# A change to a kernel

A Trainium2 kernel in raw Bass. Each change is traced through the code before it is run; then its result is given, and at the end why.

## The inputs

The reference program's inputs, by name, type and shape:

~~~text
x: float32 [16, 256, 256]
ctx_1024: float32 [16, 120, 256]
L0_attn_norm1_w: float32 [256]
L0_attn_norm2_w: float32 [256]
L0_attn_conv_w: float32 [256, 4]
L0_attn_conv_b: float32 [256]
L0_attn_wq: float32 [256, 256]
L0_attn_wk: float32 [256, 256]
L0_attn_wv: float32 [256, 256]
L0_attn_wb: float32 [256, 16]
L0_attn_wa: float32 [256, 16]
L0_attn_wo: float32 [256, 256]
L0_attn_wg: float32 [256, 691]
L0_attn_wu: float32 [256, 691]
L0_attn_wd: float32 [691, 256]
L0_xattn_Wq: float32 [256, 256]
L0_xattn_bq: float32 [256]
L0_xattn_Wk: float32 [256, 256]
L0_xattn_bk: float32 [256]
L0_xattn_Wv: float32 [256, 256]
L0_xattn_bv: float32 [256]
L0_xattn_Wo: float32 [256, 256]
L0_xattn_bo: float32 [256]
L0_ffn_Wr: float32 [256, 8]
L0_ffn_br: float32 [8]
L0_ffn_W1: float32 [8, 256, 1024]
L0_ffn_b1: float32 [8, 1024]
L0_ffn_W2: float32 [8, 1024, 512]
L0_ffn_b2: float32 [8, 512]
L0_ffn_W3: float32 [8, 512, 256]
L0_ffn_b3: float32 [8, 256]
~~~

## The kernel

This version passes the check below. Parts that the changes do not touch are left out, as marked.

~~~python
import math
from contextlib import ExitStack
from functools import partial
import concourse.bass as bass
from concourse import mybir
F32 = mybir.dt.float32
I32 = mybir.dt.int32
U32 = mybir.dt.uint32
ALU = mybir.AluOpType
ACT = mybir.ActivationFunctionType
AX = mybir.AxisListType.X
P = 128
NB, T, D = 16, 256, 256
G = D // P
J = T // P
JB, TB = J, P
PT = P // 2
PARTS = T // PT
U = NB // (G * P // PT)
NU = PARTS * U
XS = 3
R, Q, V, KN, KB = 8, 4, 4, 4, 2
CHUNKS = TB // R
EARLY = 4
H, HD = 16, 16
# ... lines 26 to 71 left out
def scan_state(arena, bank, sem):
    s = {n: shaped(arena(math.prod(dims)), dims) for n, dims in (
        ("q", (2, HD, TB)), ("k", (2, HD, TB)),
        ("vo", (2, HD, TB)),
        ("gate", (JB, 2, 3, TB)),
        ("S", (2, R, HD, HD)),
        ("sk", (2, V, HD, HD + 1)),
        ("so", (2, Q, HD, HD)),
        ("rq", (2, TB)),
        ("qn", (2, R, HD)),
        ("w", (2, HD)))}
    sizes = (2 * KN * HD, 2 * 2 * R, HD * HD)
    s["kn"], s["scale"], s["outer"] = (
        shaped(bank[:, sum(sizes[:i]):sum(sizes[:i + 1])], dims) for i, dims in enumerate(((2, KN, HD), (2, 2, R), (HD, HD))))
    s["spare"] = bank[:, sum(sizes):]
    s["flat"] = s["sk"].rearrange("p h n v d -> p (h n v d)")
    for n in ("scale_done", "qn_done", "kn_done", "v_done", "sk_done", "w_done", "outer_done", "S_done"):
        s[n] = sem("s_" + n)
    for n in ("S_read", "o_fold", "o_done", "o_out"):
        s[n] = [sem(f"s_{n}{h}") for h in range(2)]
# ... lines 92 to 94 left out
def scaled(s, which, u, n):
    return s["scale"][:, :, which, u % R:u % R + n].rearrange("p h (t o) -> p h t o", o=1).to_broadcast([P, 2, n, HD])
# ... lines 97 to 99 left out
def next_values(nc, s, jb, t, u, n):
    nc.vector.tensor_tensor(s["sk"][:, :, u % V:u % V + n, :, HD], s["in"][jb]["vo"][:, :, :, bass.ds(t, n)].rearrange("p h d t -> p h t d"),
# ... lines 102 to 107 left out
def state_product(nc, dve, s, jb, c, u, h):
    n = (c + jb * CHUNKS) * (2 * R) + (2 * u + h + 1)
    dve.wait_ge(s["S_done"], n)
    if h == 0 and u == 0 and isinstance(c, int) and c == 0:
        dve.wait_ge(s["kn_done"], jb * (TB // KB) + 1)
    nc.vector.tensor_tensor(s["sk"][:, h, u % V, :, 0:HD], s["S"][:, h, (u - 1) % R], s["kn"][:, h, u % KN:u % KN + 1].to_broadcast([P, HD, HD]),
                            ALU.mult).then_inc(s["sk_done"], 1)
def state_weights(nc, dve, s, jb, c, u, h):
# ... lines 116 to 120 left out
    nc.vector.tensor_reduce(s["w"][:, h], s["sk"][:, h, u % V], AX, ALU.add).then_inc(s["w_done"], 1)
def state_outer(nc, dve, s, jb, c, u, h):
# ... lines 123 to 127 left out
    nc.vector.tensor_tensor(s["outer"][:], s["w"][:, h].rearrange("p (v o) -> p v o", o=1).to_broadcast([P, HD, HD]),
                            s["kn"][:, h, u % KN:u % KN + 1].to_broadcast([P, HD, HD]), ALU.mult).then_inc(s["outer_done"], 1)
# ... lines 130 to 162 left out
def next_queries(nc, s, jb, c):
    x, now = s["in"][jb], bass.ds(c * R, R)
    nc.gpsimd.tensor_tensor(s["qn"][:], x["q"][:, :, :, now].rearrange("p h d t -> p h t d"),
                            x["rq"][:, :, now].rearrange("p h (t o) -> p h t o", o=1).to_broadcast([P, 2, R, HD]),
                            ALU.mult).then_inc(s["qn_done"], 1)
def read_out(nc, pool, s, jb, c, z, h):
    g = c + jb * CHUNKS
    done = g * (R // Q) + z
    vo, now = s["in"][jb]["vo"], bass.ds(c * R + z * Q, Q)
# ... lines 172 to 177 left out
    nc.gpsimd.tensor_tensor(x, s["S"][:, h, z * Q:(z + 1) * Q],
                            s["qn"][:, h, z * Q:(z + 1) * Q].rearrange("p t (o d) -> p t o d", o=1).to_broadcast([P, Q, HD, HD]),
                            ALU.mult).then_inc(s["S_read"][h], 1)
    pool.wait_ge(s["S_read"][h], done + 3)
    for f, half in enumerate((8, 4, 2)):
        nc.gpsimd.tensor_tensor(x[:, :, :, 0:half], x[:, :, :, 0:half], x[:, :, :, half:2 * half], ALU.add).then_inc(s["o_fold"][h], 1)
        pool.wait_ge(s["o_fold"][h], done * 3 + (f + 1))
    nc.gpsimd.tensor_tensor(vo[:, h, :, now].rearrange("p v t -> p t v"), x[:, :, :, 0], x[:, :, :, 1],
                            ALU.add).then_inc(s["o_done"][h], 1)
def store_o(sp, s, k, jb, vo, h):
    sp.wait_ge(s["o_done"][h], 1 + (jb + 1) * (TB // Q))
    sp.dma_start(k["o"][jb, h * (NB // 4):(h + 1) * (NB // 4)].rearrange("m g q (h d) t -> (m g q h) d t", d=HD), vo[:, h]).then_inc(s["o_out"][h], 16)
def front_and_scan(nc, sem, w, k, s, arena):
    ident = k["ident"]
    with ExitStack() as ctx:
        sb = lambda n, shape, d=F32: ctx.enter_context(nc.sbuf_tensor("f_" + n, shape, d))
        ps = lambda n, shape: ctx.enter_context(nc.psum_tensor("f_" + n, shape, F32))
        wqkv = sb("wqkv", [P, 3, G, D])
        wba = sb("wba", [P, G, 48])
        n1 = sb("n1", [P, G])
        cw, cb = sb("cw", [P, G, KC]), sb("cb", [P, G])
        xt = sb("xt", [P, XS, 2, D])
        ss, ms, rstd = (sb(n, [P, XS, 2]) for n in ("ss", "ms", "rstd"))
        xn = sb("xn", [P, 2, 2, D])
        xT = sb("xT", [P, 2, G, 4, PT + KC - 1])
        tail = sb("tail", [P, 2, U, G, 4, KC - 1])
        acc = sb("acc", [P, G, 4, PT])
        wkv = sb("wkv", [P, 4 * D])
# ... lines 206 to 212 stand in the diff
        squares = shaped(arena(HD * TB), (HD, TB))
        lens, roots = shaped(arena(4 * TB), (2, 2, TB)), sb("roots", [P, 2, 2, TB])
        alpha_bias, len_eps, tiny = (sb(n, [P, 1]) for n in ("alpha_bias", "len_eps", "tiny"))
        gain, share = sb("gain", [P, 2, TB]), sb("share", [P, 2, TB])
        wk, wv = (wkv[:, i * G * D:(i + 1) * G * D].rearrange("p (g n) -> p g n", g=G) for i in range(2))
        bk, bkp = sb("bk", [P, G]), sb("bkp", [P, G, 2])
        bv, ones = sb("bv", [1, D]), sb("ones", [1, CTX])
        number, bit, parity = sb("number", [P, 1], I32), sb("bit", [P, 1], I32), sb("parity", [P, 2])
        ct, cT = shaped(acc[0:CTX].rearrange("c g b t -> c (g b t)"), (2, D)), sb("cT", [P, 2, G, CTX])
        kE = shaped(arena(2 * G * 2 * CTX), (2, G, 2, CTX))
        vP = sb("vP", [CTX, 2, H // 2, 2, 2 * HD])
        pT = ps("pT", [P, G, 4, PT])
        pp = ps("pp", [P, 4, G, 2 * TB])
        pa = ps("pa", [P, G, 2 * TB])
        squared = ps("squared", [P, 2, D])
        pc = pp[:, 0, :, 0:CTX]
        pk = pa[:, :, 0:CTX]
        pv = pp[:, 1, 0]
        small_in, w_in, zeroed, set_up, kv_in, taps_done, prepared = (
            sem("f_" + n) for n in ("small_in", "w_in", "zeroed", "set_up", "kv_in", "taps_done", "prepared"))
        BIT, ODD, EVEN, NORM1, BIAS_K = 1, 2, 3, 4, 4 + G
# ... lines 234 to 240 stand in the diff
        raw_in = {n: [sem(f"f_raw_in_{n}{h}") for h in range(2)] for n in "kqv"}
        gate_in = [sem(f"f_gate_in{h}") for h in range(2)]
        gate_done, both_done, share_done, sq_done, fold_done, root_done, rn_done = (
            sem("f_" + n) for n in ("gate_done", "both_done", "share_done", "sq_done", "fold_done", "root_done", "rn_done"))
        lens_done = sem("f_lens_done")
        summed = lambda p, i: (p - 2) * 2 + i + 1
        GAIN, ROOT = 1, 2
        INVERSE, QUERIES, SCALED = 1, 2, 3
        SHARE, SIGNED = 1, 2
        rooted = lambda p, what: 2 * p + what
        inverted = lambda p, what: 3 * p + what
        shared = lambda p, what: 2 * p + what
        cT_done, cT_out, k_done, v_done, kE_done, vP_done = (
            sem("f_" + n) for n in ("cT_done", "cT_out", "k_done", "v_done", "kE_done", "vP_done"))
        NSMALL, NW = 4, 5
# ... lines 256 to 261 stand in the diff
            eng.wait_ge(evac_done, n * 4 + 4)
            for i in range(2):
# ... lines 264 to 270 stand in the diff
                part, u, s = n // U, n % U, n % XS
                if n >= XS:
                    sp.wait_ge(xn_done, (n - XS + 1) * 2)
                for q in range(2):
                    sp.dma_start(xt[q * PT:(q + 1) * PT, s], w["x"].rearrange("(u a q) (j t) f -> j u q t a f", u=U, a=2, j=PARTS)[part, u, q]).then_inc(x_in[s], 16)
            def load_weights():
                for i, name in enumerate(("L0_attn_wq", "L0_attn_wk", "L0_attn_wv")):
                    sp.dma_start(wqkv[:, i], w[name].rearrange("(g p) n -> p g n", p=P)).then_inc(w_in, 16)
                sp.wait_ge(set_up, 1)
                with nc.allow_non_contiguous_dma(reason="small vectors"):
                    sp.dma_start(wba[:, :, 0:H], w["L0_attn_wb"].rearrange("(g p) n -> p g n", p=P)).then_inc(w_in, 16)
                    sp.dma_start(wba[:, :, 32:32 + H], w["L0_attn_wa"].rearrange("(g p) n -> p g n", p=P)).then_inc(w_in, 16)
                    sp.wait_ge(small_in, 16 * NSMALL)
                    sp.dma_start(bk[:], column(w["L0_xattn_bk"])).then_inc(small_in, 16)
                    sp.dma_start(bv[:], row(w["L0_xattn_bv"], 1)).then_inc(small_in, 16)
            def load_raw(part, h, some=range(4)):
                units = U * part + U // 2 * (h + 1)
# ... lines 288 to 297 stand in the diff
                        sp.wait_ge(out[i], 16 * units)
                        sp.dma_start(dst[:, h, :, now], k["qkv"][i, rows].rearrange("u a g q (h d) t -> (u a g q h) d t", d=HD)).then_inc(raw_in[name][h], 16)
            for n in range(U):
                load_rows(n)
                if n == 1:
                    load_weights()
            for h in range(2):
                load_raw(0, h)
            for n in range(U, NU):
                load_rows(n)
                if n in (2 * U + 1, 2 * U + 2):
                    load_raw(1, n - 2 * U - 1)
            sp.wait_ge(conv_done, NU * TAPS)
            for t, name in ((wk, "Wk"), (wv, "Wv")):
                sp.dma_start(t, w["L0_xattn_" + name].rearrange("(g p) n -> p g n", p=P)).then_inc(kv_in, 16)
            def contexts(a, b, c):
                if a:
                    n, slot, m = a
                    if since(n, 2):
                        sp.wait_ge(cT_done, n - 1)
                    sp.dma_start(ct[:, slot], w["ctx_1024"][bass.ds(n, 1)].rearrange("o c f -> c (o f)")).then_inc(ct_in[slot], 16)
                if c:
                    n, slot, m = c
                    sp.wait_ge(kE_done, (n + 1) * 2 * G)
                    sp.dma_start(k["kE"][bass.ds(n, 1)].rearrange("o p x -> p (o x)"), kE[:, slot].rearrange("p g a c -> p (g a c)")).then_inc(kv_out[slot], 16)
                    sp.wait_ge(vP_done, (n + 1) * 2)
                    sp.dma_start(k["vP"][bass.ds(n, 1)].rearrange("o p x -> p (o x)"), vP[:, slot].rearrange("c h a d -> c (h a d)")).then_inc(kv_out[slot], 16)
            later = {1 + i: (2 + i // 4 % 2, i // 8, range(i % 4, i % 4 + 1)) for i in range(16)}
            for step in range(NB + 2):
                contexts(*((n, n % 2, n // 2) if 0 <= n < NB else None for n in (step, step - 1, step - 2)))
                if step in later:
                    load_raw(*later[step])
# ... lines 330 to 336 left out
            for h in range(2):
                store_o(sp, s, k, 0, vo, h)
        @block.gpsimd
        def _(pool):
            nc.gpsimd.memset(wba[:], 0.0).then_inc(set_up, 1)
            nc.gpsimd.memset(ident[:], 0.0).then_inc(zeroed, 1)
# ... lines 343 to 354 left out
            nc.gpsimd.affine_select(out=ident[:], in_=ident[:], compare_op=ALU.not_equal, fill=1.0, base=0,
                                    pattern=[[-1, P]], channel_multiplier=1).then_inc(set_up, 1)
            pool.wait_ge(set_up, SETUPS)
            def inverse_rms(n, slot):
                pool.wait_ge(ss_done, n * 2 + 2)
                nc.gpsimd.tensor_tensor(ms[:, slot], ss[:, slot], k["eps"][:, 0], ALU.add).then_inc(rstd_done, 1)
                pool.wait_ge(rstd_done, n * 2 + 1)
                nc.gpsimd.tensor_tensor(rstd[:, slot], ms[:, slot], k["exponent"][:], ALU.pow).then_inc(rstd_done, 1)
            for step in range(U + 3):
                if step < U:
# ... lines 365 to 378 left out
            def chunk(c, units={}):
                for z in range(R // Q):
                    outputs(c, z)
                    if z in units:
                        n, slot = units[z]
                        inverse_rms(n, slot % XS)
            for c in range(3):
                chunk(c, {z: (U + c * 2 + z, U + c * 2 + z) for z in range(2)})
# ... lines 387 to 396 left out
        def _(dve):
            dve.wait_ge(set_up, SETUPS)
            nc.vector.tensor_scalar(bit[:], number[:], HD.bit_length() - 1, 1, ALU.logical_shift_right, ALU.bitwise_and).then_inc(prepared, 1)
# ... lines 400 to 402 left out
            nc.vector.tensor_scalar(parity[:, 0:1], parity[:, 1:2], -1.0, 1.0, ALU.mult, ALU.add).then_inc(prepared, 1)
            dve.wait_ge(small_in, 16 * NSMALL)
            nc.vector.tensor_scalar(n1[:], n1[:], float(D) ** 0.5, None, ALU.mult).then_inc(prepared, 1)
            def step(a, b):
                if b:
                    n, slot, m = b
# ... lines 409 to 411 left out
                    for c in range(KC):
                        for g in range(G):
                            src = xT[:, slot, g, :, c:c + PT]
                            if c == 0:
                                ins = nc.vector.tensor_scalar(acc[:, g], src, cw[:, g, 0:1], cb[:, g:g + 1], ALU.mult, ALU.add)
                            else:
                                dve.wait_ge(conv_done, n * TAPS + ((c - 1) * G + g + 1))
                                ins = nc.vector.scalar_tensor_tensor(acc[:, g], src, cw[:, g, c:c + 1], acc[:, g], ALU.mult, ALU.add)
                            ins.then_inc(conv_done, 1)
                if a:
                    n, slot, m = a
                    dve.wait_ge(rstd_done, n * 2 + 2)
                    if since(n, 2):
                        dve.wait_ge(T_done, n - 1)
                    for q in range(2):
                        nc.vector.tensor_scalar(xn[:, slot, q], xt[:, n % XS, q], rstd[:, n % XS, q:q + 1], None, ALU.mult).then_inc(xn_done, 1)
            def lengths(some, h):
                p = some * 2 + h
                jb, now, n = spans[some]
                def gates():
                    dve.wait_ge(gate_done, 2 * (p + 1))
                    beta, alpha = (s["gate"][:, jb, h, 1 + i, now] for i in range(2))
                    if some:
                        dve.wait_ge(share_done, shared(p - 2, SIGNED))
                    nc.vector.tensor_tensor(gain[:, h, 0:n], beta, alpha, ALU.mult).then_inc(both_done, 1)
                def shares():
                    beta = s["gate"][:, jb, h, 1, now]
                    dve.wait_ge(root_done, rooted(p, GAIN))
                    nc.vector.reciprocal(share[:, h, 0:n], gain[:, h, 0:n]).then_inc(share_done, 1)
                    dve.wait_ge(share_done, shared(p, SHARE))
                    nc.vector.scalar_tensor_tensor(beta, beta, -1.0, share[:, h, 0:n], ALU.mult, ALU.mult).then_inc(share_done, 1)
# ... lines 443 to 453 stand in the diff
                    dve.wait_ge(root_done, rooted(p, ROOT))
                    nc.vector.reciprocal(key_scale, roots[:, h, 0, 0:n]).then_inc(rn_done, 1)
                    nc.vector.reciprocal(s["in"][jb]["rq"][:, h, now], roots[:, h, 1, 0:n]).then_inc(rn_done, 1)
                    dve.wait_ge(rn_done, inverted(p, INVERSE))
                    nc.vector.tensor_tensor(key_scale, key_scale, gain[:, h, 0:n], ALU.mult).then_inc(rn_done, 1)
                return (gates, inverse, shares) if some else (partial(sums, 0), partial(sums, 1), gates, inverse, shares)
            def ready(some, parts):
                for h in range(2):
                    dve.wait_ge(raw_in["k"][h], 16 * parts)
                    dve.wait_ge(raw_in["v"][h], 16 * parts)
                dve.wait_ge(share_done, shared(2 * some + 1, SIGNED))
                dve.wait_ge(rn_done, inverted(2 * some + 1, SCALED))
            def with_lengths(some, c, places, last=False):
                parts = [*lengths(some, 0), *lengths(some, 1)]
                for u in range(2 * R):
                    scan_step(nc, dve, s, 0, c + u // R, u % R, last=last and u >= R)
                    if u in places:
                        parts[places.index(u)]()
            for n in range(U + 1):
                step((n, n % 2, n // 2) if n < U else None, (n - 1, (n - 1) % 2, (n - 1) // 2) if n else None)
            dve.wait_ge(small_in, 16 * (NSMALL + 2))
# ... lines 475 to 495 left out
            dve.wait_ge(s["S_done"], 2 + 2 * TB)
# ... lines 497 to 501 left out
        def _(act):
# ... lines 503 to 509 left out
            def squares_of(n):
# ... lines 511 to 513 left out
                for q in range(2):
                    nc.scalar.activation(squared[:, q], xt[:, n % XS, q], ACT.Square, accum_out=ss[:, n % XS, q:q + 1]).then_inc(ss_done, 1)
            def step(a, b, c):
                if c is not None:
                    projected(c, 0)
                if a is not None and a >= U:
                    n, slot = a, a % 2
                    act.wait_ge(rstd_done, n * 2 + 2)
                    act.wait_ge(T_done, n - 1)
                    for q in range(2):
                        nc.scalar.activation(xn[:, slot, q], xt[:, n % XS, q], ACT.Copy, scale=rstd[:, n % XS, q:q + 1]).then_inc(xn_done, 1)
                if a is not None and a + 1 < (U if a < U else NU):
                    squares_of(a + 1)
                if b is not None:
                    n, slot = b, b % 2
# ... lines 529 to 531 left out
                    if n >= U:
                        for g in range(G):
                            nc.scalar.activation(xc[:, slot, g].rearrange("p b t -> p (b t)"), pa[:, g], ACT.Silu, bias=cb[:, g:g + 1]).then_inc(xc_done, 1)
                    else:
                        nc.scalar.activation(xc[:, slot], acc[:], ACT.Silu).then_inc(xc_done, 1)
                if c is not None:
                    projected(c, 1)
                if a is not None:
                    n, slot = a, a % 2
                    act.wait_ge(T_done, n + 1)
                    if n >= 2:
                        act.wait_ge(conv_done, (n - 1) * TAPS)
                    if n >= U:
                        nc.scalar.activation(xT[:, slot, :, :, 0:KC - 1], tail[:, (n // U + 1) % 2, n % U], ACT.Copy)
                    for g in range(G):
                        nc.scalar.activation(xT[:, slot, g, :, KC - 1:], pT[:, g], ACT.Copy, scale=n1[:, g:g + 1]).then_inc(xT_done, 1)
                        if n < NU - U:
                            nc.scalar.activation(tail[:, n // U % 2, n % U, g], pT[:, g, :, PT - KC + 1:], ACT.Copy, scale=n1[:, g:g + 1]).then_inc(tail_done, 1)
                if c is not None:
                    projected(c, 2)
                    gates(c)
            def projected(n, i):
                act.wait_ge(proj_done, n * 4 + (i + 1))
                if n >= 1:
                    act.wait_ge(out[i], n * 16)
                nc.scalar.activation(st[:, i].rearrange("p a g x -> p g a x"), pp[:, i].rearrange("p g (a x) -> p g a x", a=2), ACT.Copy).then_inc(evac_done, 1)
                act.wait_ge(evac_done, n * 4 + (i + 1))
                act.dma_start(k["qkv"][i, n].rearrange("a g q p t -> p (a g q) t"),
# ... lines 560 to 570 stand in the diff
                p = some * 2 + h
                jb, now, n = spans[some]
                parts = some + 1 if some < 2 else PARTS
                def gates():
                    act.wait_ge(gate_in[h], 32 * parts)
                    beta, alpha = (s["gate"][:, jb, h, 1 + i, now] for i in range(2))
                    nc.scalar.activation(beta, beta, ACT.Sigmoid).then_inc(gate_done, 1)
                    nc.scalar.activation(alpha, alpha, ACT.Sigmoid, bias=alpha_bias[:, 0:1]).then_inc(gate_done, 1)
                def square(i):
# ... lines 580 to 592 stand in the diff
                def root():
                    if some:
                        act.wait_ge(lens_done, summed(p, 1))
                    else:
                        act.wait_ge(fold_done, (p + 1) * 8)
                    src = squared if some else lens[:, h]
                    nc.scalar.activation(roots[:, h, :, 0:n], src[:, :, 0:n], ACT.Sqrt, bias=len_eps[:, 0:1]).then_inc(root_done, 1)
                return partial(square, 0), partial(square, 1), gates, gain_root, root
            def units(first, last, between):
                squares_of(first)
                for at in range(first, last + 2):
                    step(*(at - d if first <= at - d < last else None for d in range(3)))
                    for part in between.get(at, ()):
                        part()
            keys, queries, set_gates, gain_root, root = lengths(0, 0)
            units(0, U, {U: (keys,), U + 1: (queries, set_gates, gain_root, root, *lengths(0, 1))})
            for c in range(KC):
                for g in range(G):
                    nc.scalar.activation(taps[:, c, g], ident[:], ACT.Copy, scale=cw[:, g, c:c + 1]).then_inc(taps_done, 1)
            units(U, NU, {2 * U + 2: (*lengths(1, 0), *lengths(1, 1))})
            act.wait_ge(prepared, BIAS_K)
            def keys_values(a, b):
                if a:
                    n, slot, m = a
# ... lines 617 to 619 left out
                    nc.scalar.activation(cT[:, slot], pc, ACT.Copy).then_inc(cT_out, 1)
                if b:
                    n, slot, m = b
                    act.wait_ge(k_done, n + 1)
                    if since(n, 2):
                        act.wait_ge(kv_out[slot], m * 32)
                    for g in range(G):
                        for p in range(2):
                            nc.scalar.activation(kE[:, slot, g, p], pk[:, g], ACT.Identity, bias=bkp[:, g, p:p + 1],
                                                 scale=parity[:, p:p + 1]).then_inc(kE_done, 1)
                    act.wait_ge(v_done, n + 1)
                    for p in range(2):
                        nc.scalar.activation(vP[:, slot, :, p, p * HD:(p + 1) * HD],
                                             pv[0:CTX].rearrange("c (h p d) -> c h p d", p=2, d=HD)[:, :, p], ACT.Copy).then_inc(vP_done, 1)
# ... lines 634 to 638 left out
        def _(pe):
            pe.wait_ge(set_up, SETUPS)
            def step(a, b, c_):
                if c_ is not None:
                    projections(c_, (0, 1))
                if a is not None:
                    n, slot = a, a % 2
                    pe.wait_ge(xn_done, (n + 1) * 2)
                    if n >= 1:
                        pe.wait_ge(xT_done, n * G)
                        pe.wait_ge(tail_done, min(n, NU - U) * G)
                    for q in range(2):
                        for g in range(G):
                            ins = nc.tensor.transpose(pT[:, g, 2 * q:2 * q + 2].rearrange("p b t -> p (b t)"), xn[:, slot, q, g * P:(g + 1) * P], ident[:])
                    ins.then_inc(T_done, 1)
                if b is not None and b >= U:
                    n, slot = b, b % 2
                    pe.wait_ge(xT_done, (n + 1) * G)
                    if n == U:
                        pe.wait_ge(taps_done, TAPS)
                        pe.wait_ge(conv_done, U * TAPS)
                    else:
                        pe.wait_ge(xc_done, U + (n - U) * G)
                    for g in range(G):
                        for c in range(KC):
                            nc.tensor.matmul(pa[:, g], taps[:, c, g], xT[:, slot, g, :, c:c + PT], start=(c == 0),
# ... lines 665 to 667 left out
            def projections(n, which):
                slot = n % 2
                if n == 0:
                    pe.wait_ge(w_in, 16 * NW)
                pe.wait_ge(xc_done, U + (n - U + 1) * G if n >= U else n + 1)
                x = lambda g: xc[:, slot, g].rearrange("p b t -> p (b t)")
                for i in which:
                    if n >= 1:
                        pe.wait_ge(evac_done, n * 4 + (i - 3))
                    if i < 3:
                        for go in range(G):
                            for g in range(G):
                                ins = nc.tensor.matmul(pp[:, i, go], wqkv[:, i, g, go * P:(go + 1) * P], x(g),
                                                       start=(g == 0), stop=(g == G - 1))
                    else:
                        for g in range(G):
                            ins = nc.tensor.matmul(pp[0:48, i, 0], wba[:, g], x(g), start=(g == 0), stop=(g == G - 1))
                    ins.then_inc(proj_done, 1)
            def lengths(some, h):
                p, n = some * 2 + h, spans[some][2]
                for i in range(2):
                    pe.wait_ge(sq_done, p * 2 + i + 1)
# ... lines 690 to 696 stand in the diff
                    step(*(at - d if first <= at - d < last else None for d in range(3)))
                    if at == 2 * U + 2:
                        for h in range(2):
                            lengths(1, h)
            pe.wait_ge(kv_in, 32)
            pe.wait_ge(evac_done, NU * 4)
            pe.wait_ge(small_in, 16 * (NSMALL + 2))
            pe.wait_ge(xc_done, U + (NU - U) * G)
            def keys_values(a, b):
                if a:
                    n, slot, m = a
                    pe.wait_ge(ct_in[slot], m * 16 + 16)
                    if since(n, 1):
                        pe.wait_ge(cT_out, n)
                    for g in range(G):
                        ins = nc.tensor.transpose(pc[:, g], ct[:, slot, g * P:(g + 1) * P], ident[0:CTX, 0:CTX])
                    ins.then_inc(cT_done, 1)
                if b:
                    n, slot, m = b
                    pe.wait_ge(cT_out, n + 1)
                    if since(n, 1):
                        pe.wait_ge(kE_done, n * (2 * G))
                    for go in range(G):
                        for g in range(G):
                            ins = nc.tensor.matmul(pk[:, go], wk[:, g, go * P:(go + 1) * P], cT[:, slot, g], start=(g == 0), stop=(g == G - 1))
# ... lines 722 to 724 left out
                    for g in range(G):
                        nc.tensor.matmul(pv[0:CTX], cT[:, slot, g], wv[:, g], start=(g == 0), stop=False)
# ... lines 727 to 730 left out
def scan_and_post(nc, sem, w, k, s, arena):
    ident, before, ones, total = k["ident"], k["before"], k["ones"], k["total"]
    SCALE = HD ** -0.5
    M, STAGES = NB // 2, "abfcde"
    DEPTH = len(STAGES)
    HALVES, HG = 4, H // 2
# ... lines 737 to 739 left out
    with ExitStack() as ctx:
        sb = lambda n, shape, d=F32: ctx.enter_context(nc.sbuf_tensor("p_" + n, shape, d))
        ps = lambda n, shape: ctx.enter_context(nc.psum_tensor("p_" + n, shape, F32))
# ... lines 743 to 754 left out
        kE, vP = sb("kE", [P, 2, G, 2, CTX]), sb("vP", [CTX, 2, H // 2, 2, 2 * HD])
        pr = shaped(arena(2 * H * CTX), (2, H, CTX))
        mx, sm, rc = (sb(n, [P, 2, H]) for n in ("mx", "sm", "rc"))
        prT = sb("prT", [CTX, H, 2 * P])
# ... lines 759 to 767 left out
        py = ps("py", [P, 2, D])
# ... lines 769 to 775 left out
        padded = sem("p_padded")
        w_in, set_up, scaled, o_in, x_in, k_in, v_in = (
            sem("p_" + n) for n in ("w_in", "set_up", "scaled", "o_in", "x_in", "k_in", "v_in"))
        (mix_done, h_done, ss_done, rstd_done, hn_done, T_done, hT_done, xh_done, kept_done) = (
            sem("p_" + n) for n in ("mix_done", "h_done", "ss_done", "rstd_done", "hn_done", "T_done", "hT_done", "xh_done",
                                    "kept_done"))
        (gu_done, gate_done, prod_done, down_done, r_done, mv_done, rs_done, x1_done) = (
            sem("p_" + n) for n in ("gu_done", "gate_done", "prod_done", "down_done", "r_done", "mv_done", "rs_done", "x1_done"))
        (x1T_done, x1T_out, xb_done, q_done, q_out, score_done, max_done, exp_done, rec_done, norm_done) = (
            sem("p_" + n) for n in ("x1T_done", "x1T_out", "xb_done", "q_done", "q_out", "score_done", "max_done", "exp_done",
                                    "rec_done", "norm_done"))
        (PT_done, PT_out, pv_done, pv_out, att_done, r2_done, mv2_done, rs2_done, x2_done, x2T_done,
         x2T_out, logit_done) = (
            sem("p_" + n) for n in ("PT_done", "PT_out", "pv_done", "pv_out", "att_done", "r2_done", "mv2_done", "rs2_done", "x2_done", "x2T_done", "x2T_out", "logit_done"))
        lg_done, choice, count_done, position, pos_out, number_done, row_out = (
            sem("p_" + n) for n in ("lg_done", "choice", "count_done", "position", "pos_out", "number_done", "row_out"))
# ... lines 792 to 802 left out
        counted, ends, tables = (sem("d_" + n) for n in ("counted", "ends", "tables"))
# ... lines 804 to 832 left out
        def close(eng, some):
            eng.wait_ge(ends, 2)
            for e in some:
# ... lines 836 to 838 left out
        def _(sp):
            stored(sp)
            with nc.allow_non_contiguous_dma(reason="small vectors"):
# ... lines 842 to 844 left out
                for part, dst, name in ((0, wg, "L0_attn_wg"), (UP_AT, wu, "L0_attn_wu")):
                    src = w[name].rearrange("(g p) n -> p g n", p=P)
                    sp.dma_start(dst[:], src[:, :, 0:WHOLE]).then_inc(w_in, 16)
                    sp.dma_start(w_last[:, :, part:part + ILAST], src[:, :, WHOLE:]).then_inc(w_in, 16)
# ... lines 849 to 858 left out
            def load(jb, step):
# ... lines 860 to 865 left out
                if "a" in on:
                    for h in range(2):
                        if isinstance(a, int) and a == M + h:
                            store_o(sp, s, k, 1, s["vo"], h)
# ... lines 870 to 895 left out
        def _(pool):
# ... lines 897 to 929 left out
            def biased(c):
# ... lines 931 to 933 left out
                nc.gpsimd.tensor_tensor(xb[:], x1[:], bo[:].rearrange("p (o f) -> p o f", o=1).to_broadcast([P, 2, D]), ALU.add).then_inc(xb_done, 1)
            def inverse_rms(a):
                pool.wait_ge(ss_done, (a + 1) * 2)
                nc.gpsimd.tensor_tensor(ms[:], ss[:], k["eps"][:, 0], ALU.add).then_inc(rstd_done, 1)
# ... lines 938 to 941 left out
            def inverse_std(n, which, mv, mv_done, ve, rs, rs_done, norm_done, norms):
                pool.wait_ge(mv_done, (n + 1) * 4)
                nc.gpsimd.tensor_tensor(ve[:], mv[:, :, 1], k["eps"][:, 1], ALU.add).then_inc(rs_done, 1)
# ... lines 945 to 957 left out
            def doubled(a):
# ... lines 959 to 961 left out
                nc.gpsimd.tensor_tensor(xh[:], xt[:], h[:], ALU.add).then_inc(xh_done, 1)
# ... lines 963 to 992 left out
        def _(dve):
            for x in (choice, position):
                dve.sem_inc(x, 1)
            def residual(a):
# ... lines 997 to 1001 left out
                nc.vector.tensor_tensor(h[:], pm[:], xt[:], ALU.add).then_inc(h_done, 1)
# ... lines 1003 to 1012 left out
            def mlp_out(f):
# ... lines 1014 to 1017 left out
                nc.vector.tensor_tensor(r[:], py[:], kept[:], ALU.add).then_inc(r_done, 1)
# ... lines 1019 to 1029 left out
            def normalise(n, q):
                dve.wait_ge(rec_done, n * 2 + (q + 1))
                nc.vector.tensor_tensor(pr[:, q], pr[:, q], rc[:, q].rearrange("p (h o) -> p h o", o=1).to_broadcast([P, H, CTX]),
                                        ALU.mult).then_inc(norm_done, 1)
            def attended(d):
# ... lines 1035 to 1038 left out
                nc.vector.tensor_tensor(r2[:], pm[:], xb[:], ALU.add).then_inc(r2_done, 1)
            def number(d):
# ... lines 1041 to 1045 left out
                nc.vector.tensor_scalar(x2[:, :, D:D + 1], x2[:, :, D:D + 1], float(further), None, ALU.add).then_inc(number_done, 1)
            def logits(e):
                dve.wait_ge(logit_done, e + 1)
                dve.wait_ge(choice, chose(e))
                nc.vector.tensor_tensor(lg, pq[:, :, 0:NE], br[:].rearrange("p (o e) -> p o e", o=1).to_broadcast([P, 2, NE]), ALU.add).then_inc(lg_done, 1)
# ... lines 1051 to 1054 left out
            def choose(e):
# ... lines 1056 to 1065 left out
                nc.vector.tensor_tensor(total[:, 1], total[:, 0], picked[:, 0], ALU.add).then_inc(choice, 1)
            def positions(e):
                dve.wait_ge(count_done, e + 1)
                nc.vector.tensor_tensor(place, places.rearrange("p (q e) -> p q e", q=2), chosen[:], ALU.mult).then_inc(position, 1)
                nc.vector.tensor_tensor(total[:, 0], total[:, 1], picked[:, 1], ALU.add).then_inc(position, 1)
                dve.wait_ge(position, placed(e, PLACED))
                nc.vector.tensor_reduce(pos, place, AX, ALU.add).then_inc(position, 1)
# ... lines 1073 to 1136 left out
            def dispatch_tables():
# ... lines 1138 to 1148 left out
                nc.vector.tensor_reduce(used[:], needs, AX, ALU.add).then_inc(tables, 1)
# ... lines 1150 to 1152 left out
                while d < NE:
                    dve.wait_ge(tables, m)
                    src, dst = upto[(m - 3) % 2], upto[(m - 2) % 2]
                    nc.vector.tensor_tensor(dst[:, NE:], src[:, NE:], src[:, NE - d:2 * NE - d], ALU.add).then_inc(tables, 1)
# ... lines 1157 to 1163 left out
                nc.vector.tensor_scalar(first_row[:], start[:], float(P), float(EMPTY), ALU.mult, ALU.add).then_inc(tables, 1)
                nc.vector.tensor_reduce(expert[:], passed, AX, ALU.add).then_inc(tables, 1)
# ... lines 1166 to 1170 left out
                nc.vector.tensor_tensor(tile_row[:], tile_row[:], over(first_row[:]), ALU.add).then_inc(tables, 1)
# ... lines 1172 to 1175 left out
                nc.vector.tensor_tensor(turn[:, 0], turn[:, 0], turn[:, 1], ALU.add).then_inc(tables, 1)
                dve.wait_ge(tables, m + 13)
                nc.vector.tensor_reduce(expert_at[:], tile_row[:], AX, ALU.add).then_inc(tables, 1)
                nc.vector.tensor_tensor(turn[:, 0], turn[:, 0], expert[:], ALU.add).then_inc(tables, 1)
                dve.wait_ge(tables, m + 15)
                nc.vector.tensor_scalar(k["x_at"][:], expert_at[:], float(EMPTY), None, ALU.add).then_inc(tables, 1)
                nc.vector.tensor_scalar(k["w_at"][:], turn[:, 0], float(WROW), None, ALU.mult).then_inc(tables, 1)
                nc.vector.tensor_scalar(k["w_loads"][:], expert[:], 16.0 * WDMAS, 16.0 * WDMAS, ALU.mult, ALU.add).then_inc(tables, 1)
                nc.vector.tensor_scalar(k["w_free"][:], end, 1.0, None, ALU.add).then_inc(tables, 1)
# ... lines 1185 to 1189 left out
        def _(act):
            act.wait_ge(w_in, 16 * NW)
            nc.scalar.activation(n2[:], n2[:], ACT.Copy, scale=float(D) ** 0.5).then_inc(scaled, 1)
            nc.scalar.activation(bq[:], bq[:], ACT.Copy, scale=SCALE).then_inc(scaled, 1)
            act.wait_ge(scaled, 2)
            act.wait_ge(padded, 3)
            def probabilities(d, some):
                for j in some:
# ... lines 1198 to 1200 left out
                    nc.scalar.activation(prT[:, j % 4 * 4:j % 4 * 4 + 4, j // 4 * P:(j // 4 + 1) * P], pP(j), ACT.Copy).then_inc(PT_out, 1)
# ... lines 1202 to 1211 left out
            def normalise(n, q):
                act.wait_ge(rec_done, n * 2 + (q + 1))
                for head in range(H):
                    ins = nc.scalar.activation(pr[:, q, head], pr[:, q, head], ACT.Copy, scale=rc[:, q, head:head + 1])
                ins.then_inc(norm_done, 1)
            def gate_out(b, i):
# ... lines 1218 to 1223 left out
                nc.scalar.activation(prod[0:c, i], up, ACT.Copy).then_inc(gate_done, 1)
            def copied(n, done, out, used, dst, src):
# ... lines 1226 to 1228 left out
                nc.scalar.activation(dst, src, ACT.Copy).then_inc(out, 1)
# ... lines 1230 to 1245 left out
            def squares(a):
# ... lines 1247 to 1249 left out
                for q in range(2):
                    nc.scalar.activation(hn[:, q], h[:, q], ACT.Square, accum_out=ss[:, q:q + 1]).then_inc(ss_done, 1)
            def normed(a):
                act.wait_ge(rstd_done, a * 2 + 2)
                for q in range(2):
                    nc.scalar.activation(hn[:, q], h[:, q], ACT.Copy, scale=rstd[:, q:q + 1]).then_inc(hn_done, 1)
            def step(jb, step):
# ... lines 1257 to 1276 left out
                if "b" in on:
# ... lines 1278 to 1280 left out
                    nc.scalar.activation(kept[:], xh[:], ACT.Copy).then_inc(kept_done, 1)
# ... lines 1282 to 1285 left out
                if "a" in on:
                    squares(a)
# ... lines 1288 to 1304 left out
                if "a" in on:
# ... lines 1306 to 1308 left out
                    for g in range(G):
                        nc.scalar.activation(hT[:, g], pm[:, g], ACT.Copy, scale=n2[:, g:g + 1]).then_inc(hT_done, 1)
# ... lines 1311 to 1315 left out
        def _(pe):
# ... lines 1317 to 1319 left out
            def transposed(dst, src, done):
                for q in range(2):
                    for g in range(G):
                        ins = nc.tensor.transpose(dst[:, g, q * P:(q + 1) * P], src[:, q, g * P:(g + 1) * P], ident[:])
                ins.then_inc(done, 1)
            def by_rows(dst, rows, wt, done):
                for q in range(2):
                    for g in range(G):
                        ins = nc.tensor.matmul(dst[:, q], rows[:, g, q * P:(q + 1) * P], wt[:, g], start=(g == 0), stop=(g == G - 1))
# ... lines 1329 to 1371 left out
            def probabilities(d, some):
                for j in some:
# ... lines 1374 to 1378 left out
                    for y in range(4):
                        ins = nc.tensor.transpose(pP(j)[:, y], pr[:, q, x * 4 + y], ident[:])
# ... lines 1381 to 1401 left out
            def step(jb, step):
# ... lines 1403 to 1469 left out
                if "b" in on:
                    for some in ((0, 1), (2, 3)):
                        if "c" in on:
                            pe.wait_ge(exp_done, c * HALVES + (some[0] // 2 + 3))
                        elif "d" in on:
                            pe.wait_ge(PT_out, d * 8 + 8)
                        for i in some:
# ... lines 1477 to 1494 left out
def load_expert(sp, w, k, e):
# ... lines 1496 to 1503 left out
    for i, (dst, src, c) in enumerate(pieces):
        if e * WDMAS + i:
            sp.wait_ge(w_in, 16 * (e * WDMAS + i))
        sp.dma_start(dst if c is None else dst.rearrange("p (c n) -> p c n", c=c), src).then_inc(w_in, 16)
def experts(nc, sem, w, k, out):
    ident, wt, w_in = k["ident"], k["wt"], k["w_in"]
    W1_AT, W2_AT, W3_AT, B3_AT = WPARTS
    with ExitStack() as ctx:
        sb = lambda n, s, d=F32: ctx.enter_context(nc.sbuf_tensor("e_" + n, s, d))
        ps = lambda n, s: ctx.enter_context(nc.psum_tensor("e_" + n, s, F32))
# ... lines 1514 to 1528 left out
        py = ps("py", [P, D])
        names = ("xT_done", "xT_out", "token_kept", "xb_done", "w1_kept", "w2_kept", "h1_done", "g1_done", "h2_done", "g2_done",
                 "y_done", "r_done", "mv_done", "rs_done", "row_done")
        (xT_done, xT_out, token_kept, xb_done, w1_kept, w2_kept, h1_done, g1_done, h2_done, g2_done,
         y_done, r_done, mv_done, rs_done, row_done) = (sem("e_" + n) for n in names)
        x_in, row_out = ([sem(f"e_{n}{s}") for s in range(2)] for n in ("x_in", "row_out"))
# ... lines 1535 to 1551 left out
        def _(pool):
            def step(a, b):
                if a:
# ... lines 1555 to 1561 left out
                    nc.gpsimd.tensor_tensor(xb[:, s], xt[:, s, 0:D], wt[:, bass.ds(at + B3_AT, D)], ALU.add).then_inc(xb_done, 1)
                if b:
                    n, s, m = b
                    pool.wait_ge(mv_done, n * 2 + 2)
                    nc.gpsimd.tensor_tensor(ve[:], mv[:, 1:2], k["eps"][:, 1, 0:1], ALU.add).then_inc(rs_done, 1)
# ... lines 1567 to 1576 left out
        def _(dve):
# ... lines 1578 to 1589 left out
            def step(a, b):
# ... lines 1591 to 1603 left out
                if b:
# ... lines 1605 to 1609 left out
                    nc.vector.tensor_tensor(r[:], py[:], xb[:, s], ALU.add).then_inc(r_done, 1)
# ... lines 1611 to 1653 left out
        def _(pe):
            def step(a, b):
                if a:
# ... lines 1657 to 1660 left out
                    for g in range(G):
                        ins = nc.tensor.transpose(pX[:, g], xt[:, s, g * P:(g + 1) * P], ident[:])
# ... lines 1663 to 1700 left out
def build(nc, w, out):
    k = {
        "qkv": nc.dram_tensor("qkv", (3, NU, 2, G, 2, P, PT), F32, kind="Internal").ap(),
        "gates": nc.dram_tensor("gates", (2, NU, 2, G, 2, H // G, PT), F32, kind="Internal").ap(),
        "o": nc.dram_tensor("o", (JB, NB // 2, G, 2, P, TB), F32, kind="Internal").ap(),
        "kE": nc.dram_tensor("kE", (NB, P, G * 2 * CTX), F32, kind="Internal").ap(),
        "vP": nc.dram_tensor("vP", (NB, CTX, H * 2 * HD), F32, kind="Internal").ap(),
        "routed": nc.dram_tensor("routed", (NE * REGION + P, XROW), F32, kind="Internal").ap(),
    }
    with ExitStack() as ctx:
        sb = lambda n, s, d=F32: ctx.enter_context(nc.sbuf_tensor(n, s, d))
        sem = lambda n: ctx.enter_context(nc.semaphore(n))
        k["ident"] = sb("ident", [P, P])
# ... lines 1714 to 1716 left out
        k["before"] = sb("before", [P, P])
# ... lines 1718 to 1720 left out
        k["w_in"], k["empty_out"], k["bias_in"] = sem("w_in"), sem("empty_out"), sem("bias_in")
        k["carry"] = sem("carry")
# ... lines 1723 to 1726 left out
        with nc.psum_tensor("scan", [P, 512], F32) as bank:
            s = scan_state(arena, bank, sem)
# ... lines 1729 to 1731 left out
            front_and_scan(nc, sem, w, k, s, arena)
# ... lines 1733 to 1739 left out
            scan_and_post(nc, sem, w, k, s, arena)
            assert taken[0] <= ARENA
        experts(nc, sem, w, k, out)
# ... lines 1743 to 1754 left out
~~~

## The check

Each version is built for the chip and then run in the instruction-level simulator with its race detector on. The run must end, and the outputs must be finite and agree with the reference within bounds. A version can fail by a data race, a semaphore race, a deadlock, NaN or inf, wrong values, a read of memory that it has not written, or a refusal by the build. The simulator fills memory that was never written with NaN and refuses most reads of bytes that still belong to an earlier tile.

## Change 1, to the kernel above

~~~diff
--- before.py
+++ after.py
@@ -206,7 +206,7 @@
         taps = wkv[:].rearrange("p (c g f) -> p c g f", c=KC, g=G)
         xc = sb("xc", [P, 2, G, 4, PT])
         st = sb("st", [P, 3, 2, G, 2 * PT])
-        bst = sb("bst", [48, 4, PT])
+        bst = sb("bst", [48, 2, 4, PT])
         raw_q, raw_k, vo = (sb(n, [P, 2, HD, TB]) for n in ("raw_q", "raw_k", "vo"))
         rq = sb("rq", [P, 2, TB])
         s["in"] = [{"q": raw_q, "k": raw_k, "vo": vo, "rq": rq}, {n: s[n] for n in ("q", "k", "vo", "rq")}]
@@ -234,7 +234,7 @@
         x_in = [sem(f"f_x_in{i}") for i in range(XS)]
         ct_in, kv_out = ([sem(f"f_{n}{i}") for i in range(2)] for n in ("ct_in", "kv_out"))
         out = [sem(f"f_out_{n}") for n in "qkv"]
-        gates_out = [sem(f"f_gates_out{i}") for i in range(2)]
+        gates_out = [[sem(f"f_gates_out{i}{slot}") for slot in range(2)] for i in range(2)]
         (ss_done, rstd_done, xn_done, T_done, tail_done, xT_done, conv_done, xc_done, proj_done, evac_done) = (
             sem("f_" + n) for n in ("ss_done", "rstd_done", "xn_done", "T_done", "tail_done", "xT_done", "conv_done",
                                     "xc_done", "proj_done", "evac_done"))
@@ -256,6 +256,7 @@
         SETUPS = 13
         MEASURE = 5
         TAPS = KC * G
+        plane = lambda i, n: squares[:, :, i * n:(i + 1) * n] if 2 * n <= TB else squares[:, :, 0:n]
         spans = ((0, slice(0, PT), PT), (0, slice(PT, TB), PT), (1, slice(0, TB), TB))
         block = ctx.enter_context(nc.Block())
         def store_gates(eng, n):
@@ -264,7 +265,7 @@
                 for g in range(G):
                     for a in range(2):
                         eng.dma_start(k["gates"][i, n, a, g].rearrange("q h t -> h q t"),
-                                      bst[32 * i + g * H // G:32 * i + (g + 1) * H // G, 2 * a:2 * a + 2]).then_inc(gates_out[n >= U], 16)
+                                      bst[32 * i + g * H // G:32 * i + (g + 1) * H // G, n % 2, 2 * a:2 * a + 2]).then_inc(gates_out[n >= U][n % 2], 16)
         @block.sync
         def _(sp):
             def load_rows(n):
@@ -288,10 +289,11 @@
                 rows = slice(units - U // 2, units)
                 jb, now = part // JB, slice(part % JB * PT, part % JB * PT + PT)
                 x = s["in"][jb]
-                for i, name, dst in ((1, "k", x["k"]), (0, "q", x["q"]), (3, None, None), (2, "v", x["vo"]))[some.start:some.stop]:
+                for i, name, dst in ((1, "k", x["k"]), (0, "q", x["q"]), (2, "v", x["vo"]), (3, None, None))[some.start:some.stop]:
                     if i == 3:
                         later = part > 0
-                        sp.wait_ge(gates_out[later], 128 * (units - U * later))
+                        for slot in range(2):
+                            sp.wait_ge(gates_out[later][slot], 64 * (units - U * later))
                         for y in range(2):
                             sp.dma_start(s["gate"][:, jb, h, 1 + y, now], k["gates"][y, rows].rearrange("u a g q h t -> (u a g q h) t")).then_inc(gate_in[h], 16)
                     else:
@@ -443,11 +445,12 @@
                 def sums(i):
                     folds = (p * 2 + i) * 4
                     dve.wait_ge(sq_done, p * 2 + i + 1)
+                    x = plane(i, n)
                     for half in (8, 4, 2, 1):
                         if half < 8:
                             dve.wait_ge(fold_done, folds)
-                        dst = squares[:, 0:half, 0:n] if half > 1 else lens[:, h, i:i + 1, 0:n]
-                        nc.vector.tensor_tensor(dst, squares[:, 0:half, 0:n], squares[:, half:2 * half, 0:n], ALU.add).then_inc(fold_done, 1)
+                        dst = x[:, 0:half] if half > 1 else lens[:, h, i:i + 1, 0:n]
+                        nc.vector.tensor_tensor(dst, x[:, 0:half], x[:, half:2 * half], ALU.add).then_inc(fold_done, 1)
                         folds += 1
                 def inverse():
                     key_scale = s["gate"][:, jb, h, 0, now]
@@ -560,11 +563,10 @@
                               st[:, i].rearrange("p a g (q t) -> p (a g q) t", q=2)).then_inc(out[i], 16)
             def gates(n):
                 act.wait_ge(proj_done, n * 4 + 4)
-                if n == U:
-                    act.wait_ge(gates_out[0], n * 128)
-                elif n >= 1:
-                    act.wait_ge(gates_out[n > U], (n - U * (n > U)) * 128)
-                nc.scalar.activation(bst[:].rearrange("p b t -> p (b t)"), pp[0:48, 3, 0], ACT.Copy).then_inc(evac_done, 1)
+                if n >= 2:
+                    later = n - 2 >= U
+                    act.wait_ge(gates_out[later][n % 2], ((n - 2 - U * later) // 2 + 1) * 128)
+                nc.scalar.activation(bst[:, n % 2].rearrange("p b t -> p (b t)"), pp[0:48, 3, 0], ACT.Copy).then_inc(evac_done, 1)
                 if n >= U:
                     store_gates(act, n)
             def lengths(some, h):
@@ -580,13 +582,13 @@
                     name = "kq"[i]
                     src = s["in"][jb][name]
                     act.wait_ge(raw_in[name][h], 16 * parts)
-                    if p < 2 and (p or i):
-                        act.wait_ge(fold_done, (p * 2 + i) * 4)
-                    elif p == 2 and i == 0:
-                        act.wait_ge(fold_done, 16)
-                    elif p >= 2:
+                    if p in (1, 2):
+                        act.wait_ge(fold_done, ((p - 1) * 2 + i + 1) * 4)
+                    elif p == 3:
+                        act.wait_ge(lens_done, summed(p - 1, i))
+                    elif p > 3:
                         act.wait_ge(lens_done, summed(p, i) - 1)
-                    nc.scalar.activation(squares[:, :, 0:n], src[:, h, :, now], ACT.Square).then_inc(sq_done, 1)
+                    nc.scalar.activation(plane(i, n), src[:, h, :, now], ACT.Square).then_inc(sq_done, 1)
                 def gain_root():
                     act.wait_ge(both_done, p + 1)
                     nc.scalar.activation(gain[:, h, 0:n], gain[:, h, 0:n], ACT.Sqrt, bias=tiny[:, 0:1]).then_inc(root_done, 1)
@@ -690,7 +692,7 @@
                     if i == 0 and p > 2:
                         pe.wait_ge(root_done, rooted(p - 1, ROOT))
                     for d in range(HD):
-                        ins = nc.tensor.matmul(squared[:, i, 0:n], ident[:], squares[:, d, 0:n], start=(d == 0), stop=(d == HD - 1))
+                        ins = nc.tensor.matmul(squared[:, i, 0:n], ident[:], plane(i, n)[:, d], start=(d == 0), stop=(d == HD - 1))
                     ins.then_inc(lens_done, 1)
             for first, last in ((0, U), (U, NU)):
                 for at in range(first, last + 2):
~~~

### Trace

1. Hunks in diff order.
 - `bst` grows from [48, 4, PT] to [48, 2, 4, PT], that is 1024 to 2048 bytes per partition.
 - `gates_out` becomes two phases by two slots, four semaphores instead of two.
 - `plane(i, n)` is new, a view of `squares`.
 - `store_gates` reads `bst[..., n % 2, ...]` and raises `gates_out[n >= U][n % 2]`.
 - `load_raw` puts v before the gates, and its gates wait covers both slots at 64 per unit.
 - `sums` folds inside `plane(i, n)`.
 - `gates(n)` on ScalarE waits for n-2 instead of n-1 and writes slot n % 2.
 - `square(i)` gets new waits and writes `plane(i, n)`.
 - PE `lengths` reads `plane(i, n)[:, d]`.

2. Constants: U = 16 / (2*128/64) = 4, PARTS = 4, NU = 16, TB = 128, PT = 64. `spans` gives n = 64 for some = 0 and 1, and n = 128 for some = 2. The condition `2 * n <= TB` is 128 <= 128, so n = 64 yields columns 0:64 for i = 0 and 64:128 for i = 1. For n = 128 it yields all 128 columns. Both lie inside `squares` (HD, TB).

3. Shapes. `bst[32*i + g*8 : 32*i + (g+1)*8, n % 2, 2*a:2*a+2]` is [8, 2, 64], matching `"q h t -> h q t"` with q = 2, h = 8, t = 64. `bst[:, n % 2]` flattens to [48, 256], as wide as `pp[0:48, 3, 0]`, 2*TB = 256. The names `f_gates_out00` to `f_gates_out11` are distinct, and a bool indexes the outer list legally. No printed line still treats `gates_out[0]` as a semaphore.

4. Can ScalarE overwrite a `bst` slot still being stored? Each n issues 2*2*2 = 8 DMAs of 16, so 128 on its slot.
 - n = 0, 1: no wait, first writes of slots 0 and 1.
 - n = 2: `later` false, `gates_out[0][0] >= (0//2+1)*128 = 128`, all of n = 0.
 - n = 4: n-2 = 2, false, `gates_out[0][0] >= 256`, n = 0 and 2.
 - n = 5: `gates_out[0][1] >= 256`, n = 1 and 3.
 - n = 6: n-2 = 4, true, `gates_out[1][0] >= 128`, n = 4.
 - n = 15: (13-4)//2+1 = 5, so 640 on `[1][1]`, n = 5, 7, 9, 11, 13.
 Every slot is freed by the exact previous user.

5. Could a later store's increments meet an earlier wait? The Trainium skill's DMA page warns that two DMAs in flight on one semaphore can satisfy a wait early. On `[0][0]`, n = 2's stores follow `eng.wait_ge(evac_done, n * 4 + 4)`, here 12. The twelfth increment is `gates(2)`'s copy, which waited for 128. So n = 2's eight DMAs start only after n = 0's eight have landed. The eight DMAs within one n share the semaphore, but each threshold is the full total for whole units. The former engine-wide ordering through n-1 is not needed, because adjacent n use different semaphores. This closes.

6. The `load_raw` wait: units = 4*part + 2*(h+1), always even. Part 0, h = 0: units 2, 128 per slot, n = 0 and 1. Part 0, h = 1: 256 per slot, n = 0 to 3. Part 1, h = 0: units 6, 64*2 = 128 on phase 1, n = 4 and 5. Part 3, h = 1: 64*12 = 768 = 6*128, n = 4, 6, ..., 14 on slot 0 and the odd ones on slot 1. By step 5 none of these can be met early. The rows read, `units - U // 2` to `units`, are covered.

7. Does the new order k, q, v, gates stall SP? v waits `out[2] >= 16 * units`. That store is issued in `projected(c, 2)`, directly before `gates(c)` for the same unit, so it needs nothing from SP's gates load. ScalarE's own `gates()` waits `gate_in[h] >= 32 * parts`, in the list at U+1 = 5, after `step` has run c = 3. For h = 0 this needs units 0 and 1 only. For h = 1 it needs unit 3, already evacuated. No cycle appears. The engine storing n < U is in left-out lines; its store waits only on `evac_done`, and ScalarE now waits later for it than before.

8. The `later` table now loads part-2 v for h = 0 at step 3 (i = 2) and gates at step 4. Is v early for its buffer or semaphore? Its destination for jb = 1 is `s["vo"]`, separate from the first half's `vo`. On `raw_in["v"]`, could part 2 be issued while part 1 is in flight? At step 3 SP has waited `cT_done >= 2`. This needs `cT_out >= 1`, so ScalarE is past `act.wait_ge(prepared, BIAS_K)`. Step 4 adds only one more context through the same PE and ScalarE chain, so the move crosses no new kind of printed wait. The DVE lines that place `ready` are left out, so this is not closed entirely. Consumers printed use `raw_in["v"]` and `gate_in` separately, none infers one from the other.

9. `square` waits, the removed ones replaced one at a time.
 - p = 0: no fold wait. i = 0 writes columns 0:64, i = 1 writes 64:128, disjoint from the fold running on plane 0.
 - p = 1: `((0)*2+i+1)*4` = 4, 8. DVE's p = 0 plane 0 folds are increments 1 to 4, plane 1 is 5 to 8. Exact.
 - p = 2: 12 and 16, p = 1's planes.
 - p = 3: `summed(2, i)` = 1, 2, PE's last matmul over plane i for p = 2. Moreover `root` for p = 2 already waited for 2.
 - p = 4: n = 128, `summed(4,0)-1` = 4, after both p = 3 sums; i = 1 waits 5. p = 5: 6, 7.
 All overwrites follow their last reader.

10. Folds: `x[:, 0:half]` with half 8, 4, 2, 1. Each later fold waits `fold_done` at folds, starting (p*2+i)*4 and rising by one, so the in-place dependency remains waited. The first fold waits `sq_done >= p*2+i+1`, and ScalarE emits squares in that order. The destination `lens[:, h, i:i+1, 0:n]` is [P, 1, 64], as are both inputs. Both SBUF inputs start in partition 0, so no quadrant concern.

11. PE reads `plane(i, n)[:, d]`, a [P, 64] or [P, 128] slice after `sq_done`. It reads exactly the columns just written. `squared` is guarded as before: i = 0 for p = 3 waits `rooted(2, ROOT)` = 6. The second group's start flag clears the bits of the bank, but the first group is finished, and data is kept; the PSUM page says bits, not data, are cleared.

12. Space: growth is 1 KiB per partition, and the total cannot be formed because ARENA, CTX and the weight buffer are in left-out lines. Two more semaphores are a small growth.

13. No fault follows from the printed lines. The riskiest new access is ScalarE's write of `bst[:, n % 2]` at n = 4, where the phase changes; it closes on `gates_out[later][n % 2]` at 256. Next is the square of p = 1, closed by `((p - 1) * 2 + i + 1) * 4`. What remains is an unseen space total and the unseen placement of `ready`. The forecast is a pass.

Verdict before the run: it passes the check (chance of passing: 84 in 100).

### Result

The version passed the check. It also gave the right result on a Trainium2 chip.

## Why change 1 passed

A near version failed with a semaphore race:

~~~text
SemaphoreRace: Activation (I-2714) waits for semaphore $137 f_gates_out0 >= 128, which can be met by Pool (I-330) (incremented it to 16), Pool (I-331) (incremented it to 32), Pool (I-332) (incremented it to 48), Pool (I-333) (incremented it to 64), Pool (I-334) (incremented it to 80), Pool (I-335) (incremented it to 96), Pool (I-336) (incremented it to 112), Pool (I-337) (incremented it to 128) and also by Pool (I-339) (incremented it to 144), Pool (I-340) (incremented it to 160), Pool (I-341) (incremented it to 176), Pool (I-342) (incremented it to 192), Pool (I-343) (incremented it to 208), Pool (I-344) (incremented it to 224), Pool (I-345) (incremented it to 240), Pool (I-346) (incremente [cut]
~~~

From that version to this one:

~~~diff
--- before.py
+++ after.py
@@ -235,5 +235,5 @@
         ct_in, kv_out = ([sem(f"f_{n}{i}") for i in range(2)] for n in ("ct_in", "kv_out"))
         out = [sem(f"f_out_{n}") for n in "qkv"]
-        gates_out = [sem(f"f_gates_out{i}") for i in range(2)]
+        gates_out = [[sem(f"f_gates_out{i}{slot}") for slot in range(2)] for i in range(2)]
         (ss_done, rstd_done, xn_done, T_done, tail_done, xT_done, conv_done, xc_done, proj_done, evac_done) = (
             sem("f_" + n) for n in ("ss_done", "rstd_done", "xn_done", "T_done", "tail_done", "xT_done", "conv_done",
@@ -266,5 +266,5 @@
                     for a in range(2):
                         eng.dma_start(k["gates"][i, n, a, g].rearrange("q h t -> h q t"),
-                                      bst[32 * i + g * H // G:32 * i + (g + 1) * H // G, n % 2, 2 * a:2 * a + 2]).then_inc(gates_out[n >= U], 16)
+                                      bst[32 * i + g * H // G:32 * i + (g + 1) * H // G, n % 2, 2 * a:2 * a + 2]).then_inc(gates_out[n >= U][n % 2], 16)
         @block.sync
         def _(sp):
@@ -293,5 +293,6 @@
                     if i == 3:
                         later = part > 0
-                        sp.wait_ge(gates_out[later], 128 * (units - U * later))
+                        for slot in range(2):
+                            sp.wait_ge(gates_out[later][slot], 64 * (units - U * later))
                         for y in range(2):
                             sp.dma_start(s["gate"][:, jb, h, 1 + y, now], k["gates"][y, rows].rearrange("u a g q h t -> (u a g q h) t")).then_inc(gate_in[h], 16)
@@ -564,6 +565,6 @@
                 act.wait_ge(proj_done, n * 4 + 4)
                 if n >= 2:
-                    later = n - 1 > U
-                    act.wait_ge(gates_out[later], (n - 1 - U * later) * 128)
+                    later = n - 2 >= U
+                    act.wait_ge(gates_out[later][n % 2], ((n - 2 - U * later) // 2 + 1) * 128)
                 nc.scalar.activation(bst[:, n % 2].rearrange("p b t -> p (b t)"), pp[0:48, 3, 0], ACT.Copy).then_inc(evac_done, 1)
                 if n >= U:
~~~

The easiest place to break is ScalarE's reuse of `bst`. Two slots let the stores of units n and n+1 be in flight together, each with eight DMAs of 16 increments.

The near version counted both slots on one semaphore per phase. For n = 2 it waited `gates_out[later], (n - 1 - U * later) * 128`, which is `f_gates_out0` >= 128. Its message says Pool I-330 to I-337 can meet that wait, and also I-339 onwards. These are likely the stores of n = 0 and n = 1; the message does not name the units. A count of 128 therefore does not show that slot 0 has been read out.

This version increments `gates_out[n >= U][n % 2]` and waits `gates_out[later][n % 2], ((n - 2 - U * later) // 2 + 1) * 128`. Unit 2's stores wait `evac_done` 12, made by the `bst` copy that itself waited for unit 0's 128, so only unit 0 can supply those 128. SP's `sp.wait_ge(gates_out[later][slot], 64 * (units - U * later))` is also a whole number of units per slot.

The message objects to a wait that two sets of increments can meet, and the Trainium skill's DMA page advises one semaphore per in-flight slot, not one per stream.

The trace in hindsight. The forecast was right. Steps 4 and 5 decided it: step 5 asked whether a later store's increments could meet an earlier wait, which is the near version's failure, and closed it on the per-slot semaphore and `evac_done` 12. The counts recompute: 640 for n = 15, 768 for part 3, fold waits 4, 8, 12 and 16, and sums 4 to 7. Step 8 left the placement of `ready` open because its lines are left out, and step 12 left the space total open; the passing build and simulator run settle both for the check. Step 7 noted that the engine storing the early units is in left-out lines; the near version's message shows Pool.

To carry over. When a staging buffer filled by compute and drained by DMA goes from one slot to two, check that each slot has its own completion semaphore, or that every increment a wait does not count is ordered after that wait or after the increments it counts, and that each wait equals the full count of that slot's earlier users.
